# Two cross-attention layers, each followed by top-two routed experts

A Trainium2 kernel in raw Bass, and a series of changes to it. Each change is traced through the code, then its result is given.

The kernel takes 32 sequences in eight chunks of four through two layers of normalisation, cross-attention, residual and experts. Each engine runs its own program over the same numbered slots: in a slot the PE scores four heads of one sequence and later turns, sums and projects older ones, while preparation of later chunks and routing of finished chunks are placed at the offsets in `NEAR`, `FAR` and `POST`. Semaphores with running counts order the engines. `Waits` drops a wait whose count its engine has already waited for. Small rings and halves hold the data in flight, and PSUM banks outside the score, turn and sum banks are handed out by `misc` together with the count that frees them.

## The inputs

The reference program's inputs, by name, type and shape:

~~~text
x: float32 [32, 128, 128]
ctx_1024: float32 [32, 120, 128]
fside_BxSxS2_0: float32 [32, 128, 120]
mask_BxSxS2_ik1: int32 [32, 128, 120]
mask_1x1xSxS2_bk1: bool [1, 1, 128, 120]
g_xattn: float32 [2]
g_ffn: float32 [2]
L0_xattn_wq_k: float32 [128, 128]
L0_xattn_wq_b: float32 [128]
L0_xattn_wk_k: float32 [128, 128]
L0_xattn_wk_b: float32 [128]
L0_xattn_wv_k: float32 [128, 128]
L0_xattn_wv_b: float32 [128]
L0_xattn_wo_k: float32 [128, 128]
L0_xattn_wo_b: float32 [128]
L0_ffn_Wg: float32 [128, 8]
L0_ffn_W1: float32 [8, 128, 512]
L0_ffn_b1: float32 [8, 512]
L0_ffn_W2: float32 [8, 512, 128]
L0_ffn_b2: float32 [8, 128]
L1_xattn_w_q: float32 [128, 128]
L1_xattn_b_q: float32 [128]
L1_xattn_w_k: float32 [128, 128]
L1_xattn_b_k: float32 [128]
L1_xattn_w_v: float32 [128, 128]
L1_xattn_b_v: float32 [128]
L1_xattn_w_o: float32 [128, 128]
L1_xattn_b_o: float32 [128]
L1_ffn_Wg: float32 [8, 128]
L1_ffn_W1: float32 [8, 512, 128]
L1_ffn_b1: float32 [8, 512]
L1_ffn_Wo: float32 [128, 256]
L1_ffn_bo: float32 [128]
~~~

## The kernel

This version passes the check below. Parts that the changes do not touch are left out, as marked.

~~~python
from contextlib import ExitStack
import concourse.bass as bass
from concourse import mybir
B, S, S2, D = 32, 128, 120, 128
H = 16
DH = D // H
E = 8
HID0 = 512
HID1 = 256
TOPK = 2
TOKENS = B * S
CAP = -(-TOKENS * TOPK * 105 // (E * 100))
SLOTS = E * CAP
CB = 4
NCH = B // CB
CT = CB * S
CK = CB * S2
RING = 3
RING_Y = 8
PAIRS = H // 2
HALF = 64
SLOT_ROWS = 6 * DH
SPARE = HALF - SLOT_ROWS
EPS_LN = 1e-5
EPS_GATE = 1e-9
SCALE = 1.0 / float(DH) ** 0.5
NEG_ADD = -998244352.0
NEG_SET = -float(2 ** 100)
SKIP = float(2 ** 20)
ALU = mybir.AluOpType
ACT = mybir.ActivationFunctionType
# ... lines 32 to 37 left out
AX_X = mybir.AxisListType.X
RING_O = 8
RING_E = 4
NC0 = HID0 // 128
GW = 3 * 128
GROUPS = [(a, min(GW, CAP - a)) for a in range(0, CAP, GW)]
NG = len(GROUPS)
JOBS = [(e, a, w) for e in range(E) for a, w in GROUPS]
NJ = len(JOBS)
LAG_TURN, LAG_INV, LAG_ROWS, LAG_SUM, LAG_O = 3, 6, 8, 9, 11
ROUTE_STEPS = 26
WEIGH_STEPS = 17
PAIRS_E = E // 2
R_UP, R_SG, R_GA, R_ACC = 3, 3, 4, 3
UNITS = B * PAIRS_E
class Waits:
    def __init__(self, eng):
        self.eng, self.stood = eng, {}
    def wait_ge(self, sem, value):
        if value > self.stood.get(sem.name, 0):
            self.stood[sem.name] = value
            self.eng.wait_ge(sem, value)
def start_slot(P):
    return {1: 0, 2: 5}.get(P, 16 * (P - 2))
NEAR = dict(k_project=0, k_take=1, k_part0=1, k_left0=1, k_part1=2, k_left1=2, k_out=(1, 2, 3), k_fetch=12,
            stat=0, power=1, norm=3, turn=4, turned=5, bias=8,
            q_project=5, q_take=6, q_part0=6, q_left0=6, q_part1=7, q_left1=7, q_out=(6, 7, 8), q_fetch=12)
FAR = dict(k_project=0, k_take=1, k_part0=2, k_left0=3, k_part1=3, k_left1=4, k_out=(5, 7, 9), k_fetch=16,
           stat=0, power=1, norm=4, turn=12, turned=13, bias=14,
           q_project=16, q_take=17, q_part0=18, q_left0=19, q_part1=19, q_left1=20, q_out=(21, 23, 25), q_fetch=28)
def prep_at(P):
    return NEAR if P == 1 else FAR
POST = dict(stat=0, power=1, norm=4, turn=12, turned=13, gate=16, logits=17, top=18, one_hot=19, exp=20,
            ranks=23, take_ranks=24, positions=25, slots=27, send=28, weigh=24, add_bo=29)
def out_slot(c):
    return 4 * (CB * c + CB - 1) + LAG_O
OUT = dict(project=2, add=4)
def after_slot(j):
    return out_slot(j) + OUT["add"] + 1
SLOTS_MAIN = out_slot(NCH - 1) + 1
SLOTS_ALL = after_slot(NCH - 1) + POST["send"] + CB * TOPK + 1
def step_count(n, k):
    return n * ROUTE_STEPS + k if n < NCH else NCH * ROUTE_STEPS + (n - NCH) * WEIGH_STEPS + k
def flamingo(nc, t, out, scratch):
    top = ExitStack()
    def sem(name):
        return top.enter_context(nc.semaphore(name))
    def sems(name, n):
        return [sem(f"{name}{k}_") for k in range(n)]
    def sb(stack, name, shape, dt=F32):
        return stack.enter_context(nc.sbuf_tensor(name, shape, dt))
# ... lines 89 to 114 left out
    ps = top.enter_context(nc.psum_tensor("psum", [128, 8, 512], F32))
# ... lines 116 to 141 left out
            def buf(name, shape, dt=F32):
                return sb(stack, f"{name}{l}", shape, dt)
# ... lines 144 to 188 left out
    def laid(flat, dt, lo, n, width):
        return flat.bitcast(dt)[:, lo:lo + n * width].rearrange("p (s n) -> p s n", s=n)
# ... lines 191 to 194 left out
    S_BANKS, T_BANKS, BANK_AV = (0, 1, 2), (3, 4), 5
    H_BANKS, TURN_BANKS, Y_BANKS = (0, 1, 2, 3), (4, 5), (6, 7)
    A_BANKS, B_BANKS = (0, 1, 2), (3, 4, 5)
# ... lines 198 to 232 left out
    def group_rows(n):
        full_, part_ = divmod(JOBS[n][2], 128)
        return full_, part_
# ... lines 236 to 245 left out
    def ln_slot(who, n):
        return 0 if who == 0 else 1 + n % 2
    def split_of(k, C):
        width = CK if k else CT
        return full[:, k, 0:width], parts[:, k, :, 0:width], (k_out if k else q_out), (k_part if k else q_part), (k_left if k else q_left)
# ... lines 251 to 254 left out
    def row_behind(w, lag, at):
        i, p = divmod(w, PAIRS_E)
        return i - lag if p == at and 0 <= i - lag < B else None
    def tensor_program(pe):
# ... lines 259 to 269 left out
        def turn_rows(who, n):
            bank = misc(("T", who, n), ln_Tout[who], n + 1)
            on.wait_ge(ld_first, 96)
            on.wait_ge(ln_norm[who], CB * (n + 1))
            for b in range(CB):
                ins = pe.transpose(bank[:, b * S:(b + 1) * S], xn[:, ln_slot(who, n), b, :], ident[:, :])
            ins.then_inc(ln_T[who], 1)
# ... lines 277 to 309 left out
        def turn_exps(l, i, r):
            G = 4 * (l * B + i) + r
# ... lines 312 to 328 left out
        def turn_inverse(l, i):
            U = l * B + i
# ... lines 331 to 333 left out
        def out_project(l, c):
            C = l * NCH + c
            bank = misc(("o", C), x_new, C + 1)
            on.wait_ge(o_T, CB * (C + 1))
            for b in range(CB):
                ins = pe.matmul(bank[:, b * D:(b + 1) * D], atts[l].oT[:, (CB * c + b) % RING_O, :], wo[:, l, :], start=True, stop=True)
            ins.then_inc(mm_o, 1)
        def gate_logits(n):
            bank = misc(("gate", n), rt, step_count(n, 1))
            on.wait_ge(ln_Tout[1], n + 1)
            for b in range(CB):
                ins = pe.matmul(bank[:, b * E:(b + 1) * E], xnT[:, 1, b * S:(b + 1) * S], wg[:, n // NCH, :], start=True, stop=True)
            ins.then_inc(mm_gate, 1)
        def ranks(n):
            bank = misc(("rank", n), rt, step_count(n, 10))
            on.wait_ge(run0, 2)
            on.wait_ge(rt, step_count(n, 8))
            for b in range(CB):
                srcs = [(tri_b, oh_b[:, b, :])] + [(ones_b, oh_b[:, j, :]) for j in range(b)] + [(ones_b, run_b[:, :])]
                for s_, (lhs, rhs) in enumerate(srcs):
                    ins = pe.matmul(bank[:, b * E:(b + 1) * E], lhs, rhs, start=(s_ == 0), stop=(s_ == len(srcs) - 1))
            ins.then_inc(mm_rank, 1)
        def behind(l, s):
            for P in range(1, NCH + 2):
                o, at = s - start_slot(P), prep_at(P)
                if o == at["k_project"] and (l == 0 or 1 < P < NCH):
                    project_k(l * NCH + P)
                if o == at["turn"] and P < NCH:
                    turn_rows(0, l * NCH + P)
                if o == at["q_project"] and P < NCH:
                    project_q(l * NCH + P)
            for j in range(NCH):
                o, n = s - after_slot(j), l * NCH + j
                if s - out_slot(j) == OUT["project"]:
                    out_project(l, j)
                if o == POST["turn"]:
                    turn_rows(1, n)
                if o == POST["gate"]:
                    gate_logits(n)
                if o == POST["ranks"] and l == 0:
                    ranks(n)
        def attention(l):
            if l == 0:
                project_k(0)
            turn_rows(0, l * NCH)
            project_q(l * NCH)
            if l == 0:
                project_v(0)
            for s in range(SLOTS_MAIN):
                i, r = divmod(s, 4)
                if i < B:
                    scores(l, i, r)
                if 0 <= s - LAG_TURN < 4 * B:
                    turn_exps(l, *divmod(s - LAG_TURN, 4))
                if (s - LAG_ROWS) % 4 == 0 and 0 <= s - LAG_ROWS < 4 * B:
                    turn_inverse(l, (s - LAG_ROWS) // 4)
                if (s - LAG_SUM) % 4 == 0 and 0 <= s - LAG_SUM < 4 * B:
                    weighted_sums(l, (s - LAG_SUM) // 4)
                if s % 16 == 12 and s // 16 + 1 < NCH:
                    project_v(l * NCH + s // 16 + 1)
                behind(l, s)
# ... lines 395 to 486 left out
    def scalar_program(act):
        on = Waits(act)
        def take_turned(who, n):
            on.wait_ge(ln_T[who], n + 1)
            if who == 0:
                on.wait_ge(mm_q, n)
            else:
                on.wait_ge(mm_gate, n)
            if who and n >= NCH:
                on.wait_ge(not_last_done, 1)
                on.wait_ge(xT_out, 16 * (n - NCH))
                act.activation(xTs[:, :], ps[:, bank_of[("T", who, n)], :], ACT.Identity, bias=ident[:, D - 1:D], scale=not_last[:, 0:1]).then_inc(f_xT, 1)
            act.copy(xnT[:, who, :], ps[:, bank_of[("T", who, n)], :]).then_inc(ln_Tout[who], 1)
        def take_projected(k, C):
            l = C // NCH
            f, p, dram_out, part, left = split_of(k, C)
            on.wait_ge(mm_k if k else mm_q, C + 1)
            on.wait_ge(cols_done, 2)
            on.wait_ge(left, 2 * C)
            act.activation(f, ps[:, bank_of[("k" if k else "q", C)], 0:CK if k else CT], ACT.Identity, bias=cols[:, 2 * l + k:2 * l + k + 1],
                           scale=1.0 if k else SCALE).then_inc(k_proj if k else q_proj, 1)
        def part0(k, C):
            f, p, dram_out, part, left = split_of(k, C)
            on.wait_ge(k_proj if k else q_proj, C + 1)
            on.wait_ge(dram_out, 48 * C)
            act.copy(p[:, 0, :], f).then_inc(part, 1)
# ... lines 513 to 516 left out
        def exps(l, i, r):
            U = l * B + i
            G = 4 * U + r
            on.wait_ge(row_max, G + 1)
            on.wait_ge(turned, G - RING_E + 1)
            on.wait_ge(inverse, U - 1)
            for u in range(4):
                h = 4 * r + u
# ... lines 525 to 527 left out
        def take_exps(l, i, r):
            U = l * B + i
            on.wait_ge(turned, 4 * U + r + 1)
            on.wait_ge(av, U - 1)
            act.copy(atts[l].expT[:, i % 2, 4 * r:4 * r + 4, :], ps[0:S2, T_BANKS[(4 * U + r) % 2], :].rearrange("p (h q) -> p h q", h=4)).then_inc(taken_a, 1)
        def take_inverse(l, i):
            U = l * B + i
            on.wait_ge(inv_T, U + 1)
            on.wait_ge(o_T, U - 1)
            act.copy(atts[l].rden[:, i % 2, :], ps[:, bank_of[("i", U)], 0:S]).then_inc(inv_rows, 1)
        def early(l, s):
            if (s - LAG_ROWS) % 4 == 1 and 0 < s - LAG_ROWS < 4 * B:
# ... lines 540 to 543 left out
                    take_projected(1, C)
                if P < NCH and o == at["turned"]:
                    take_turned(0, C)
                if P < NCH and o == at["q_take"]:
                    take_projected(0, C)
            for j in range(NCH):
                if s - after_slot(j) == POST["turned"]:
                    take_turned(1, l * NCH + j)
        def behind(l, s):
            for P in range(1, NCH + 2):
                o, C, at = s - start_slot(P), l * NCH + P, prep_at(P)
                if (l == 0 or 1 < P < NCH) and o == at["k_part0"]:
                    part0(1, C)
                if P < NCH and o == at["q_part0"]:
                    part0(0, C)
            for j in range(NCH):
                o, n = s - after_slot(j), l * NCH + j
                if l == 0 and o == POST["exp"]:
                    on.wait_ge(rt, step_count(n, 7))
                    act.activation(gate_e[:, 1, :], gate_e[:, 0, :], ACT.Exp).then_inc(r_exp, 1)
                if l == 1 and o == POST["exp"]:
                    on.wait_ge(rt, step_count(n, 8))
                    act.activation(cw[:, 1], cw[:, 0], ACT.Exp).then_inc(c_exp, 1)
                    act.activation(csum[:, 1, :], csum[:, 0, :], ACT.Exp).then_inc(c_exp, 1)
        def attention(l):
            if l == 0:
                take_projected(1, 0)
                part0(1, 0)
            take_turned(0, l * NCH)
            if l == 0:
                make_gates()
            take_projected(0, l * NCH)
            part0(0, l * NCH)
            for s in range(SLOTS_MAIN):
                i, r = divmod(s, 4)
                early(l, s)
                if l == 1 and r == (LAG_TURN + 3) % 4 and 0 <= s - LAG_TURN < 4 * B:
                    take_exps(l, *divmod(s - LAG_TURN, 4))
                if i < B:
                    exps(l, i, r)
                behind(l, s)
# ... lines 585 to 589 left out
        def e_gelus(n):
# ... lines 591 to 593 left out
            for q in range(NC0):
                on.wait_ge(e_up, NC0 * n + q + 1)
                act.activation(hT[:, n % 2, q, 0:w], ps[:, H_BANKS[q], 0:w], ACT.Gelu_apprx_tanh, bias=b1[:, e_, q:q + 1]).then_inc(e_gelu, 1)
        def experts0():
            e_high(0)
# ... lines 599 to 611 left out
        def expert1(w):
# ... lines 613 to 628 left out
            if i_turn is not None:
                on.wait_ge(f_turn, i_turn + 1)
                on.wait_ge(f_out, i_turn - 1)
                act.copy(gT[:, i_turn % 2, :], ps[:, bank_of[("turn", i_turn)], 0:2 * S]).then_inc(f_gT, 1)
        attention(0)
        for s in range(SLOTS_MAIN, SLOTS_ALL):
# ... lines 635 to 644 left out
    def vector_program(dve):
        on = Waits(dve)
        def stat_rows(who, n, l, c):
            st, m_v = stats[:, who], mv[:, who]
            if who == 0:
                wait_x(on, l, c)
            else:
                on.wait_ge(x_new, l * NCH + c + 1)
            on.wait_ge(ln_aggr[who], CB * n)
            for b in range(CB):
                dve.bn_stats(st[:, b, :], x[:, c * CB + b, :]).then_inc(ln_stats[who], 1)
            on.wait_ge(ln_stats[who], CB * (n + 1))
            on.wait_ge(ln_norm[who], CB * n)
            for b in range(CB):
                dve.bn_aggr(m_v[:, b, :], st[:, b, :]).then_inc(ln_aggr[who], 1)
        def take_v(C):
            l = C // NCH
            on.wait_ge(mm_v, C + 1)
            on.wait_ge(v_spread, CB * (C - 1))
            dve.tensor_tensor(v_rows[:, C % 2], ps[0:S2, bank_of[("v", C)], :].rearrange("p (b d) -> p b d", b=CB),
                              bv[0:S2, l:l + 1, :].broadcast_to([S2, CB, D]), ALU.add).then_inc(v_done, 1)
        def maxima(l, i, r):
            U = l * B + i
            G = 4 * U + r
# ... lines 669 to 672 left out
        def take_exps(l, i, r):
            U, (c, b) = l * B + i, divmod(i, CB)
            dst, src = atts[l].expT[:, i % 2, 4 * r:4 * r + 4, :], ps[0:S2, T_BANKS[(4 * U + r) % 2], :].rearrange("p (h q) -> p h q", h=4)
            on.wait_ge(turned, 4 * U + r + 1)
            on.wait_ge(av, U - 1)
            if l == 0:
                on.wait_ge(group_in[c % 2], 16 * (c // 2 + 1))
                dve.tensor_tensor(dst, src, att0.gT[:, c % 2, b:b + 1, :].broadcast_to([S2, 4, S]), ALU.mult).then_inc(taken_v, 1)
            else:
                dve.tensor_copy(dst, src).then_inc(taken_v, 1)
        def invert(l, i):
            U = l * B + i
            on.wait_ge(exp_done, 4 * U + 4)
            dve.reciprocal(atts[l].inv[:, i % 2, :], atts[l].den[:, i % 2, :]).then_inc(inverse, 1)
        def spread_inverse(l, i):
            U = l * B + i
            on.wait_ge(inverse, U + 1)
            on.wait_ge(inv_T, U - 1)
            dve.tensor_copy(atts[l].invs[:, i % 2], atts[l].inv[:, i % 2, :].rearrange("p (h o) -> p h o", o=1).broadcast_to([S, H, DH])).then_inc(inv_spread, 1)
        def scale(l, i):
            U = l * B + i
            on.wait_ge(av, U + 1)
            on.wait_ge(mm_o, l * NCH + i // CB - 1)
            on.wait_ge(inv_rows, U + 1)
            dve.tensor_tensor(atts[l].oT[:, i % RING_O, :], ps[:, BANK_AV, 0:S], atts[l].rden[:, i % 2, :], ALU.mult).then_inc(o_T, 1)
        def add_out(l, c):
            C = l * NCH + c
            xs = x[:, c * CB:(c + 1) * CB, :]
            on.wait_ge(mm_o, C + 1)
            on.wait_ge(x_bias, CB * (C + 1))
            dve.scalar_tensor_tensor(xs, ps[:, bank_of[("o", C)], :].rearrange("p (b d) -> p b d", b=CB), tg_x[:, l:l + 1], xs, ALU.mult, ALU.add).then_inc(x_new, 1)
        def take_logits(n):
            on.wait_ge(mm_gate, n + 1)
            on.wait_ge(rt, step_count(n, 0))
            dve.tensor_copy(lg[:], ps[:, bank_of[("gate", n)], 0:CB * E].rearrange("p (b e) -> p b e", b=CB)).then_inc(rt, 1)
        def top_two(n):
            on.wait_ge(rt, step_count(n, 1))
            for b in range(CB):
                ins = dve.max(mx8[:, b, :], lg[:, b, :])
            ins.then_inc(rt, 1)
            on.wait_ge(rt, step_count(n, 2))
            for b in range(CB):
                ins = dve.max_index(ix8[:, b, :], mx8[:, b, :], lg[:, b, :])
            ins.then_inc(rt, 1)
        def one_hot(n):
            on.wait_ge(rt, step_count(n, 3))
            dve.tensor_copy(ixf[:], ix8[:, :, 0:TOPK].rearrange("p b k -> p k b")).then_inc(rt, 1)
            on.wait_ge(rt, step_count(n, 4))
            on.wait_ge(ld_w, 128)
            for j in range(TOPK):
                dve.tensor_tensor(oh[:, j], iota8[:].rearrange("p (o e) -> p o e", o=1).broadcast_to([S, CB, E]),
                                  ixf[:, j, :].rearrange("p (b o) -> p b o", o=1).broadcast_to([S, CB, E]), ALU.is_equal).then_inc(rt, 1)
        def choose_sum(n):
            dve.tensor_tensor(gate_e[:, 0, :], mx8[:, :, 1], mx8[:, :, 0], ALU.subtract).then_inc(rt, 1)
            on.wait_ge(rt, step_count(n, 6))
            dve.tensor_tensor(oh_b[:], oh[:, 0], oh[:, 1], ALU.add).then_inc(rt, 1)
        def take_ranks(n):
            on.wait_ge(mm_rank, n + 1)
            for j in range(TOPK):
                dve.tensor_tensor(prod[:, j], oh[:, j], ps[:, bank_of[("rank", n)], 0:CB * E].rearrange("p (b e) -> p b e", b=CB), ALU.mult).then_inc(rt, 1)
        def positions(n):
            on.wait_ge(rt, step_count(n, 10))
            dve.tensor_reduce(pos[:], prod[:], AX_X, ALU.add).then_inc(rt, 1)
            dve.tensor_reduce(tot_f[:], oh_b[:].rearrange("p b e -> p e b"), AX_X, ALU.add).then_inc(rt, 1)
            on.wait_ge(r_exp, n + 1)
            dve.tensor_scalar(gate_e[:, 2, :], gate_e[:, 1, :], 1.0, None, ALU.add).then_inc(rt, 1)
            on.wait_ge(rt, step_count(n, 11))
            dve.tensor_scalar(keep[:], pos[:], float(CAP), None, ALU.is_lt).then_inc(rt, 1)
            dve.scalar_tensor_tensor(dest[:], ixf[:], float(CAP), pos[:], ALU.mult, ALU.add).then_inc(rt, 1)
            on.wait_ge(rt, step_count(n, 12))
            dve.tensor_tensor(run_f[:], run_f[:], tot_f[:], ALU.add).then_inc(rt, 1)
            on.wait_ge(rt, step_count(n, 13))
            dve.reciprocal(gate_e[:, 0, :], gate_e[:, 2, :]).then_inc(rt, 1)
        def top_exponents(c):
            n = NCH + c
            dve.tensor_tensor(cw[:, 0], lg[:], mx8[:, :, 0:1].broadcast_to([S, CB, E]), ALU.subtract).then_inc(rt, 1)
            on.wait_ge(rt, step_count(n, 0))
            dve.tensor_tensor(csum[:, 0, :], mx8[:, :, 1], mx8[:, :, 0], ALU.subtract).then_inc(rt, 1)
        def combination(c):
            n = NCH + c
            second = csum[:, 1, :].rearrange("p (b o) -> p b o", o=1).broadcast_to([S, CB, E])
            inverse = csum[:, 3, :].rearrange("p (b o) -> p b o", o=1).broadcast_to([S, CB, E])
            on.wait_ge(c_exp, 2 * c + 2)
            dve.tensor_reduce(csum[:, 2, :], cw[:, 1], AX_X, ALU.add).then_inc(rt, 1)
            on.wait_ge(rt, step_count(n, 9))
            dve.scalar_tensor_tensor(csum[:, 2, :], csum[:, 2, :], EPS_GATE, csum[:, 1, :], ALU.mult, ALU.add).then_inc(rt, 1)
            on.wait_ge(rt, step_count(n, 10))
            dve.tensor_scalar(csum[:, 2, :], csum[:, 2, :], 1.0, None, ALU.add).then_inc(rt, 1)
            on.wait_ge(rt, step_count(n, 11))
            dve.reciprocal(csum[:, 3, :], csum[:, 2, :]).then_inc(rt, 1)
            dve.tensor_tensor(cw[:, 2], oh[:, 1], second, ALU.mult).then_inc(rt, 1)
            on.wait_ge(rt, step_count(n, 13))
            dve.tensor_tensor(cw[:, 3], cw[:, 2], oh[:, 0], ALU.add).then_inc(rt, 1)
            on.wait_ge(rt, step_count(n, 14))
            dve.tensor_tensor(comb[:, c], cw[:, 3], inverse, ALU.mult).then_inc(rt, 1)
            on.wait_ge(rt, step_count(n, 15))
            dve.tensor_reduce(csum[:, 0, :], comb[:, c], AX_X, ALU.add).then_inc(rt, 1)
        def add_y(i):
            on.wait_ge(gather[i % RING_Y], 32 * (i // RING_Y + 1))
            dve.scalar_tensor_tensor(x[:, i, :], got[:, i % RING_Y, 0, :], slot_w[:, 0, i:i + 1], x[:, i, :], ALU.mult, ALU.add).then_inc(combine, 1)
            on.wait_ge(combine, 2 * i + 1)
            dve.scalar_tensor_tensor(x[:, i, :], got[:, i % RING_Y, 1, :], slot_w[:, 1, i:i + 1], x[:, i, :], ALU.mult, ALU.add).then_inc(combine, 1)
        def early(l, s):
            if 0 < s < 16 * NCH and s % 16 == 13 and s // 16 + 1 < NCH:
                take_v(l * NCH + s // 16 + 1)
            for c in range(NCH):
                if s - out_slot(c) == OUT["add"]:
                    add_out(l, c)
                if s - after_slot(c) == POST["logits"]:
                    take_logits(l * NCH + c)
                if l == 0 and s - after_slot(c) == POST["take_ranks"]:
                    take_ranks(c)
        def behind(l, s):
            for P in range(1, NCH):
                o, C, at = s - start_slot(P), l * NCH + P, prep_at(P)
                if l == 1 and P == 2 and -5 <= o < -1:
                    add_y(CB * P + o + 5)
                if l == 1 and P > 2 and o in (-8, -6, -4, -2):
                    add_y(CB * P + (o + 8) // 2)
                if o == at["stat"]:
                    stat_rows(0, C, l, P)
            for j in range(NCH):
                o, n = s - after_slot(j), l * NCH + j
                if o == POST["stat"]:
                    stat_rows(1, n, l, j)
                if o == POST["top"]:
                    top_two(n)
                if o == POST["one_hot"]:
                    one_hot(n)
                    if l == 0:
                        choose_sum(n)
                    else:
                        top_exponents(j)
                if l == 0:
                    if o == POST["positions"]:
                        positions(n)
                else:
                    if o == POST["weigh"]:
                        combination(j)
        def attention(l):
            for s in range(SLOTS_MAIN):
                i, r = divmod(s, 4)
                early(l, s)
                if i < B:
                    maxima(l, i, r)
                if (s - LAG_INV) % 4 == 0 and 0 <= s - LAG_INV < 4 * B:
                    invert(l, (s - LAG_INV) // 4)
                if 0 <= s - LAG_TURN < 4 * B and (l == 0 or (s - LAG_TURN) % 4 < 3):
                    take_exps(l, *divmod(s - LAG_TURN, 4))
                if (s - LAG_INV) % 4 == 0 and 0 <= s - LAG_INV < 4 * B:
                    spread_inverse(l, (s - LAG_INV) // 4)
                if (s - LAG_O) % 4 == 0 and 0 <= s - LAG_O < 4 * B:
                    scale(l, (s - LAG_O) // 4)
                behind(l, s)
        def split_low0(e_):
            on.wait_ge(ld_e[min(e_, 1)], 32)
            on.wait_ge(e_up, NC0 * NG * (e_ - 1))
            dve.tensor_copy(w1h[:, e_ % 2], w1[:, e_]).then_inc(e_w, 1)
            on.wait_ge(e_w, 2 * e_ + 1)
            dve.tensor_tensor(w1l[:, e_ % 2], w1[:, e_], w1h[:, e_ % 2].bitcast(F32), ALU.subtract).then_inc(e_w, 1)
        def e_low(n):
            w = JOBS[n][2]
            on.wait_ge(e_T_high, n + 1)
            dve.tensor_tensor(xel[:, n % 2, 0:w], ps[:, TURN_BANKS[n % 2], 0:w], xeh[:, n % 2, 0:w].bitcast(F32), ALU.subtract).then_inc(e_T_low, 1)
        def e_take(n):
            e_, a, w = JOBS[n]
# ... lines 839 to 858 left out
        def low_weights(e_):
            on.wait_ge(f_wh, e_ + 1)
            dve.tensor_tensor(vl[:, e_, :], vw[:, e_, :], vh[:, e_, :].bitcast(F32), ALU.subtract).then_inc(f_wl, 1)
        def low_rows(c):
            on.wait_ge(f_xh, c + 1)
            dve.tensor_tensor(xl[:, c % 2, :], xT1[:, c % 2, :], xh[:, c % 2, :].bitcast(F32), ALU.subtract).then_inc(f_xl, 1)
# ... lines 865 to 912 left out
        on.wait_ge(ld_bo1, 16)
        dve.tensor_scalar(vbo[:], vbo[:], tg_f[:, 1:2], None, ALU.mult).then_inc(vbo_done, 1)
        dve.tensor_scalar(not_last[:], ident[:, D - 1:D], -1.0, 1.0, ALU.mult, ALU.add).then_inc(not_last_done, 1)
        for i in range(CB):
            add_y(i)
# ... lines 918 to 927 left out
    def gpsimd_program(pool):
        on = Waits(pool)
        def clear_ring(r):
            pool.memset(kop[:, r].rearrange("p a b c -> p (a b c)").bitcast(U32), 0).then_inc(kop_zero, 1)
        def powers(who, n):
            r_s, m_v = rs[:, who], mv[:, who]
            on.wait_ge(const, 1)
            on.wait_ge(ln_aggr[who], CB * (n + 1))
            on.wait_ge(ln_norm[who], CB * n)
            pool.tensor_scalar(r_s[:, 4, :], m_v[:, :, 1], EPS_LN, None, ALU.add).then_inc(ln_pow[who], 1)
            on.wait_ge(ln_pow[who], 2 * n + 1)
            pool.tensor_tensor(r_s[:, 0, :], r_s[:, 4, :], half_c[:, :], ALU.pow).then_inc(ln_pow[who], 1)
            y, t_, r, m_r = (r_s[:, j, :] for j in range(4))
            on.wait_ge(ln_pow[who], 2 * n + 2)
            pool.tensor_tensor(t_, y, y, ALU.mult).then_inc(ln_rstd[who], 1)
            on.wait_ge(ln_rstd[who], 6 * n + 1)
            pool.tensor_tensor(t_, r_s[:, 4, :], t_, ALU.mult).then_inc(ln_rstd[who], 1)
            on.wait_ge(ln_rstd[who], 6 * n + 2)
            pool.tensor_scalar(t_, t_, -0.5, 1.5, ALU.mult, ALU.add).then_inc(ln_rstd[who], 1)
            on.wait_ge(ln_rstd[who], 6 * n + 3)
            pool.tensor_tensor(r, t_, y, ALU.mult).then_inc(ln_rstd[who], 1)
            on.wait_ge(ln_rstd[who], 6 * n + 4)
            pool.tensor_scalar(t_, m_v[:, :, 0], -1.0, None, ALU.mult).then_inc(ln_rstd[who], 1)
            on.wait_ge(ln_rstd[who], 6 * n + 5)
            pool.tensor_tensor(m_r, t_, r, ALU.mult).then_inc(ln_rstd[who], 1)
        def normalise_rows(who, n, c):
            slot, r_s = ln_slot(who, n), rs[:, who]
            on.wait_ge(ln_rstd[who], 6 * (n + 1))
            if who == 0:
                on.wait_ge(ln_T[0], n)
            elif n < NCH:
                on.wait_ge(scatter[n % 2], 128 * (n // 2))
            else:
                on.wait_ge(scatter[n % 2], 128 * (NCH // 2))
                on.wait_ge(ln_T[1], n - 1)
            for b in range(CB):
                pool.tensor_scalar(xn[:, slot, b, :], x[:, c * CB + b, :], r_s[:, 2, b:b + 1], r_s[:, 3, b:b + 1], ALU.mult, ALU.add).then_inc(ln_norm[who], 1)
        def spread_v(l, i):
            U, (c, b) = l * B + i, divmod(i, CB)
            dst, v = vx[:, i % 2, :], v_rows[:, c % 2, b, :]
            on.wait_ge(v_done, l * NCH + c + 1)
            on.wait_ge(spread0, 1)
            on.wait_ge(av, U - 1)
            pool.tensor_copy(bass.AP(dst.tensor, dst.offset, [list(dst.ap[0]), [128, 4], [40, 4], [1, DH]]), v.rearrange("p (j g d) -> p j g d", j=4, g=4)).then_inc(v_spread, 1)
        def left0(k, C):
            f, p, dram_out, part, left = split_of(k, C)
            on.wait_ge(part, 2 * C + 1)
            pool.tensor_tensor(f, f, p[:, 0, :], ALU.subtract).then_inc(left, 1)
        def part1(k, C):
            f, p, dram_out, part, left = split_of(k, C)
            on.wait_ge(left, 2 * C + 1)
            pool.tensor_copy(p[:, 1, :], f).then_inc(part, 1)
        def left1(k, C):
            f, p, dram_out, part, left = split_of(k, C)
            on.wait_ge(part, 2 * C + 2)
            pool.tensor_tensor(p[:, 2, :], f, p[:, 1, :], ALU.subtract).then_inc(left, 1)
        def add_bias(C):
            l, c = divmod(C, NCH)
            on.wait_ge(ln_norm[0], CB * (C + 1))
            on.wait_ge(bo_done, 2)
            for b in range(CB):
                pool.tensor_tensor(x[:, c * CB + b, :], x[:, c * CB + b, :], bo[:, l, :], ALU.add).then_inc(x_bias, 1)
        def masks(c):
            on.wait_ge(mask_in, 16 * (c + 1))
            on.wait_ge(score, 16 * (c - 1))
            pool.tensor_scalar(att0.neg[:, c % 2], att0.m_in[:], -NEG_ADD, NEG_ADD, ALU.mult, ALU.add).then_inc(neg_done, 1)
        def one_mask():
            on.wait_ge(mask_in, 16 * (NCH + 1))
            pool.tensor_scalar(att1.neg[:, 0, 0, :], att1.m_in[:], NEG_SET, None, ALU.mult).then_inc(neg_done, 1)
        def slots(n):
            sl = slice(n * CB, (n + 1) * CB)
            on.wait_ge(rt, step_count(n, 17))
            pool.tensor_scalar(slot_get[:, :, sl], dest[:], float(SLOTS - 1), None, ALU.min).then_inc(rt, 1)
            pool.tensor_scalar(tmp[:], keep[:], -SKIP, SKIP, ALU.mult, ALU.add).then_inc(rt, 1)
            pool.tensor_copy(run_b[:], run_f[:]).then_inc(rt, 1)
            pool.tensor_tensor(gate_e[:, 1, :], gate_e[:, 1, :], gate_e[:, 0, :], ALU.mult).then_inc(rt, 1)
            on.wait_ge(rt, step_count(n, 19))
            pool.tensor_tensor(tmp[:], dest[:], tmp[:], ALU.add).then_inc(rt, 1)
            on.wait_ge(rt, step_count(n, 22))
            pool.tensor_copy(slot_put[:, :, sl], tmp[:]).then_inc(rt, 1)
            on.wait_ge(rt, step_count(n, 23))
            pool.tensor_scalar(tmp[:], keep[:], tg_f[:, 0:1], None, ALU.mult).then_inc(rt, 1)
            on.wait_ge(rt, step_count(n, 24))
            for j in range(TOPK):
                pool.tensor_tensor(slot_w[:, j, sl], gate_e[:, j, :], tmp[:, j, :], ALU.mult).then_inc(rt, 1)
        def send(c, m):
            b, j = divmod(m, TOPK)
            on.wait_ge(rt, step_count(c, 23))
            on.wait_ge(zeroed, 16 * -(-SLOTS // 1024))
            pool.indirect_dma_start(scratch["xe"][:, :], bass.IndirectOffsetOnAxis(slot_put[:, j, c * CB + b:c * CB + b + 1], 0),
                                    xn[:, ln_slot(1, c), b, :], None, bounds_check=SLOTS - 1, oob_is_err=False).then_inc(scatter[c % 2], 16)
        def add_bo(c):
            n = NCH + c
            on.wait_ge(rt, step_count(n, 16))
            on.wait_ge(ln_norm[1], CB * (n + 1))
            on.wait_ge(vbo_done, 1)
            xs = x[:, c * CB:(c + 1) * CB, :]
            pool.tensor_tensor(bo_part[:], vbo[:].rearrange("p (o d) -> p o d", o=1).broadcast_to([S, CB, D]),
                               csum[:, 0, :].rearrange("p (b o) -> p b o", o=1).broadcast_to([S, CB, D]), ALU.mult).then_inc(bo_part_done, 1)
            on.wait_ge(bo_part_done, c + 1)
            pool.tensor_tensor(xs, xs, bo_part[:], ALU.add).then_inc(rt, 1)
        def bring(i, j):
            wait_y_out(on, NJ)
            on.wait_ge(rt, step_count(NCH - 1, ROUTE_STEPS))
            on.wait_ge(combine, 2 * (i - RING_Y) + 2)
            pool.indirect_dma_start(got[:, i % RING_Y, j, :], None, scratch["y"][:, :], bass.IndirectOffsetOnAxis(slot_get[:, j, i:i + 1], 0),
                                    bounds_check=SLOTS - 1, oob_is_err=True).then_inc(gather[i % RING_Y], 16)
        def behind(l, s):
            for P in range(1, NCH + 2):
                o, C, at = s - start_slot(P), l * NCH + P, prep_at(P)
                ahead = 16 if P == 3 else 22
                if l == 1 and 2 < P < NCH and 0 <= o + ahead < TOPK * CB:
                    bring(CB * P + (o + ahead) // 2, o % 2)
                if l == 0 or 1 < P < NCH:
                    if o == at["k_left0"]:
                        left0(1, C)
                    if o == at["k_part1"]:
                        part1(1, C)
                    if o == at["k_left1"]:
                        left1(1, C)
                if P < NCH:
                    if o == at["power"]:
                        powers(0, C)
                    if o == at["norm"]:
                        normalise_rows(0, C, P)
                    if o == at["q_left0"]:
                        left0(0, C)
                    if o == at["q_part1"]:
                        part1(0, C)
                    if o == at["q_left1"]:
                        left1(0, C)
                    if o == at["bias"]:
                        add_bias(C)
            if l == 1 and s % 8 == 4 and s // 8 < E:
                less_last(s // 8)
            if l == 0 and s == 0:
                clear_ring(2)
            if l == 0 and s % 16 == 2 and s // 16 + 1 < NCH:
                masks(s // 16 + 1)
            for j in range(NCH):
                o = s - after_slot(j)
                if o == POST["power"]:
                    powers(1, l * NCH + j)
                if o == POST["norm"]:
                    normalise_rows(1, l * NCH + j, j)
                if l == 0 and o == POST["slots"]:
                    slots(j)
                if l == 1 and o == POST["add_bo"]:
                    add_bo(j)
                if l == 0 and 0 <= o - POST["send"] < CB * TOPK:
                    send(j, o - POST["send"])
        def attention(l):
            for s in range(SLOTS_MAIN):
                i, r = divmod(s, 4)
                if r == 0 and 0 <= i - 1 < B:
                    spread_v(l, i - 1)
                behind(l, s)
        def less_last(e_):
            on.wait_ge(ld_f1, 32)
            on.wait_ge(ld_last[e_ % 2], 16 * (e_ // 2 + 1))
            pool.tensor_tensor(vw[:, e_, :], vw[:, e_, :], vlast[:, e_ % 2, :], ALU.subtract).then_inc(f_less, 1)
        def expert1(w):
            i, c, b, p = of_unit(w)
# ... lines 1091 to 1140 left out
    def sync_program(sp):
        on = Waits(sp)
        def load_rows(k, c0, c1):
            sp.dma_start(x[:, c0 * CB:c1 * CB, :], t["x"][:, c0 * CB:c1 * CB, :]).then_inc(ld_rows[k], 16)
            sp.dma_start(ctxT[:, c0 * CK:c1 * CK], t["ctxT"][:, c0 * CK:c1 * CK]).then_inc(ld_rows[k], 16)
# ... lines 1146 to 1166 left out
        def ring_free(C):
            on.wait_ge(score, 16 * (C - RING + 1))
# ... lines 1169 to 1176 left out
        def fetch_k(C):
            r, c = C % RING, C % NCH
            ring_free(C)
            on.wait_ge(k_out, 48 * (C + 1))
            on.wait_ge(kop_zero, r + 1)
            for i in range(2):
                sp.dma_start(kop[HALF * i:HALF * i + SLOT_ROWS, r, :, i, :],
                             k_dram[c].rearrange("(t i d) s n -> i (d s) t n", i=2, d=DH)[i]).then_inc(k_in[r], 16)
        def load_masks(c):
            sl = slice(c * CB, (c + 1) * CB)
            on.wait_ge(neg_done, c)
            sp.dma_start(att0.m_in[:], t["mask0"][:, sl, :]).then_inc(mask_in, 16)
        def load_group(c):
            on.wait_ge(taken_v, 4 * CB * (c - 1))
            sp.dma_start(att0.gT[:, c % 2], t["groupT"][:, c * CB:(c + 1) * CB, :]).then_inc(group_in[c % 2], 16)
# ... lines 1192 to 1196 left out
        def last_row(e_):
            on.wait_ge(f_less, e_ - 1)
            sp.dma_start(vlast[:, e_ % 2, :], t["f1_w1"][D - 1, e_].partition_broadcast(D)).then_inc(ld_last[e_ % 2], 16)
        def bias_row(e_):
            on.wait_ge(f_less, e_ + 1)
            sp.dma_start(vw[D - 1:D, e_, :], t["f1_b1"][e_:e_ + 1, :]).then_inc(ld_b1, 16)
        def send_xT(c):
            on.wait_ge(f_xT, c + 1)
            sp.dma_start(scratch["xT"][c], xTs[:, :]).then_inc(xT_out, 16)
        def fetch_xT(c):
            on.wait_ge(xT_out, 16 * (c + 1))
            on.wait_ge(f_xh, c - 1)
            on.wait_ge(f_xl, c - 1)
            sp.dma_start(xT1[:, c % 2, :], scratch["xT"][c]).then_inc(xT_in[c % 2], 16)
        def behind(l, s):
            for c in range(NCH):
                if l == 1 and s - after_slot(c) == POST["turned"] + 1:
                    send_xT(c)
                    if c < 2:
                        fetch_xT(c)
            if l == 0 and s == 0:
                load_rows(1, 2, NCH)
            if l == 0 and s >= 16 and s - 16 < -(-SLOTS // 1024):
                zero_slots(s - 16)
            for P in range(1, NCH + 2):
                o, C, at = s - start_slot(P), l * NCH + P, prep_at(P)
                with_k, with_q = l == 0 or 1 < P < NCH, P < NCH
                if with_k and o in at["k_out"]:
                    parts_out(1, C, at["k_out"].index(o))
                if with_q and o in at["q_out"]:
                    parts_out(0, C, at["q_out"].index(o))
                if with_q and o == at["q_fetch"]:
                    fetch_q(C)
                if with_k and o == at["k_fetch"]:
                    fetch_k(C)
            if l == 0 and s // 16 + 1 < NCH:
                if s == 0:
                    load_masks(1)
                if s % 16 == 6 and s // 16 + 2 < NCH:
                    load_masks(s // 16 + 2)
                if s % 16 == 12:
                    load_group(s // 16 + 1)
            if l == 1 and s % 8 == 0 and 0 < s // 8 <= E:
                bias_row(s // 8 - 1)
                if s // 8 + 1 < E:
                    last_row(s // 8 + 1)
        def store(i, n):
            on.wait_ge(f_x, i + n)
            sp.dma_start(out[:, i:i + n, :], x[:, i:i + n, :]).then_inc(out_sem, 16)
# ... lines 1246 to 1251 left out
        def attention(l):
            for s in range(SLOTS_MAIN):
                behind(l, s)
# ... lines 1255 to 1335 left out
def kernel(**inputs):
# ... lines 1337 to 1346 left out
    arrays = {
# ... lines 1348 to 1371 left out
        "iota8": c(np.tile(np.arange(E), (128, 1))).astype(f),
# ... lines 1373 to 1376 left out
    t = {k: nc.dram_tensor(f"in_{k}", v.shape, mb.dt.from_np(v.dtype), kind="ExternalInput").ap() for k, v in arrays.items()}
    out = nc.dram_tensor("out_x", (S, B, D), F32, kind="ExternalOutput").ap()
    scratch = {
        "q": nc.dram_tensor("scratch_q", (NCH, D, 6, CT), BF16, kind="Internal").ap(),
        "k": nc.dram_tensor("scratch_k", (NCH, D, 6, CK), BF16, kind="Internal").ap(),
        "xe": nc.dram_tensor("scratch_xe", (SLOTS, D), F32, kind="Internal").ap(),
        "xT": nc.dram_tensor("scratch_xT", (NCH, D, CT), F32, kind="Internal").ap(),
        "y": nc.dram_tensor("scratch_y", (SLOTS, D), F32, kind="Internal").ap(),
# ... lines 1385 to 1389 left out
~~~

## The check

Each version is built for the chip and then run in the instruction-level simulator with its race detector on. The run must end, and the outputs must be finite and agree with the reference within bounds. A version can fail by a data race (a PSUM bank conflict among them), a semaphore race, a deadlock, NaN or inf, wrong values, a read of memory that it has not written, or a refusal by the build. The simulator fills memory that was never written with NaN and refuses most reads of bytes that still belong to an earlier tile.

## Change 1, to the kernel above

~~~diff
--- before.py
+++ after.py
@@ -44,7 +44,7 @@
 NG = len(GROUPS)
 JOBS = [(e, a, w) for e in range(E) for a, w in GROUPS]
 NJ = len(JOBS)
-LAG_TURN, LAG_INV, LAG_ROWS, LAG_SUM, LAG_O = 3, 6, 8, 9, 11
+LAG_TURN, LAG_INV, LAG_ROWS, LAG_SUM, LAG_O = 3, 6, 8, 9, 10
 ROUTE_STEPS = 26
 WEIGH_STEPS = 17
 PAIRS_E = E // 2
@@ -63,15 +63,15 @@
             stat=0, power=1, norm=3, turn=4, turned=5, bias=8,
             q_project=5, q_take=6, q_part0=6, q_left0=6, q_part1=7, q_left1=7, q_out=(6, 7, 8), q_fetch=12)
 FAR = dict(k_project=0, k_take=1, k_part0=2, k_left0=3, k_part1=3, k_left1=4, k_out=(5, 7, 9), k_fetch=16,
-           stat=0, power=1, norm=4, turn=12, turned=13, bias=14,
-           q_project=16, q_take=17, q_part0=18, q_left0=19, q_part1=19, q_left1=20, q_out=(21, 23, 25), q_fetch=28)
+           stat=0, power=2, norm=5, turn=10, turned=11, bias=10,
+           q_project=14, q_take=15, q_part0=16, q_left0=17, q_part1=17, q_left1=18, q_out=(19, 21, 23), q_fetch=26)
 def prep_at(P):
     return NEAR if P == 1 else FAR
-POST = dict(stat=0, power=1, norm=4, turn=12, turned=13, gate=16, logits=17, top=18, one_hot=19, exp=20,
-            ranks=23, take_ranks=24, positions=25, slots=27, send=28, weigh=24, add_bo=29)
+POST = dict(stat=0, power=2, norm=5, turn=10, turned=11, gate=14, logits=15, top=16, one_hot=17, exp=18,
+            ranks=21, take_ranks=22, positions=23, slots=24, send=26, weigh=22, add_bo=23)
 def out_slot(c):
     return 4 * (CB * c + CB - 1) + LAG_O
-OUT = dict(project=2, add=4)
+OUT = dict(project=1, add=2)
 def after_slot(j):
     return out_slot(j) + OUT["add"] + 1
 SLOTS_MAIN = out_slot(NCH - 1) + 1
@@ -819,8 +819,6 @@
                     invert(l, (s - LAG_INV) // 4)
                 if 0 <= s - LAG_TURN < 4 * B and (l == 0 or (s - LAG_TURN) % 4 < 3):
                     take_exps(l, *divmod(s - LAG_TURN, 4))
-                if (s - LAG_INV) % 4 == 0 and 0 <= s - LAG_INV < 4 * B:
-                    spread_inverse(l, (s - LAG_INV) // 4)
                 if (s - LAG_O) % 4 == 0 and 0 <= s - LAG_O < 4 * B:
                     scale(l, (s - LAG_O) // 4)
                 behind(l, s)
@@ -937,22 +935,18 @@
             pool.tensor_scalar(r_s[:, 4, :], m_v[:, :, 1], EPS_LN, None, ALU.add).then_inc(ln_pow[who], 1)
             on.wait_ge(ln_pow[who], 2 * n + 1)
             pool.tensor_tensor(r_s[:, 0, :], r_s[:, 4, :], half_c[:, :], ALU.pow).then_inc(ln_pow[who], 1)
-            y, t_, r, m_r = (r_s[:, j, :] for j in range(4))
+            y, t_, r = (r_s[:, j, :] for j in range(3))
             on.wait_ge(ln_pow[who], 2 * n + 2)
             pool.tensor_tensor(t_, y, y, ALU.mult).then_inc(ln_rstd[who], 1)
-            on.wait_ge(ln_rstd[who], 6 * n + 1)
+            on.wait_ge(ln_rstd[who], 4 * n + 1)
             pool.tensor_tensor(t_, r_s[:, 4, :], t_, ALU.mult).then_inc(ln_rstd[who], 1)
-            on.wait_ge(ln_rstd[who], 6 * n + 2)
+            on.wait_ge(ln_rstd[who], 4 * n + 2)
             pool.tensor_scalar(t_, t_, -0.5, 1.5, ALU.mult, ALU.add).then_inc(ln_rstd[who], 1)
-            on.wait_ge(ln_rstd[who], 6 * n + 3)
+            on.wait_ge(ln_rstd[who], 4 * n + 3)
             pool.tensor_tensor(r, t_, y, ALU.mult).then_inc(ln_rstd[who], 1)
-            on.wait_ge(ln_rstd[who], 6 * n + 4)
-            pool.tensor_scalar(t_, m_v[:, :, 0], -1.0, None, ALU.mult).then_inc(ln_rstd[who], 1)
-            on.wait_ge(ln_rstd[who], 6 * n + 5)
-            pool.tensor_tensor(m_r, t_, r, ALU.mult).then_inc(ln_rstd[who], 1)
         def normalise_rows(who, n, c):
             slot, r_s = ln_slot(who, n), rs[:, who]
-            on.wait_ge(ln_rstd[who], 6 * (n + 1))
+            on.wait_ge(ln_rstd[who], 4 * (n + 1))
             if who == 0:
                 on.wait_ge(ln_T[0], n)
             elif n < NCH:
@@ -961,7 +955,7 @@
                 on.wait_ge(scatter[n % 2], 128 * (NCH // 2))
                 on.wait_ge(ln_T[1], n - 1)
             for b in range(CB):
-                pool.tensor_scalar(xn[:, slot, b, :], x[:, c * CB + b, :], r_s[:, 2, b:b + 1], r_s[:, 3, b:b + 1], ALU.mult, ALU.add).then_inc(ln_norm[who], 1)
+                pool.tensor_scalar(xn[:, slot, b, :], x[:, c * CB + b, :], mv[:, who, b, 0:1], r_s[:, 2, b:b + 1], ALU.subtract, ALU.mult).then_inc(ln_norm[who], 1)
         def spread_v(l, i):
             U, (c, b) = l * B + i, divmod(i, CB)
             dst, v = vx[:, i % 2, :], v_rows[:, c % 2, b, :]
@@ -969,6 +963,11 @@
             on.wait_ge(spread0, 1)
             on.wait_ge(av, U - 1)
             pool.tensor_copy(bass.AP(dst.tensor, dst.offset, [list(dst.ap[0]), [128, 4], [40, 4], [1, DH]]), v.rearrange("p (j g d) -> p j g d", j=4, g=4)).then_inc(v_spread, 1)
+        def spread_inverse(l, i):
+            U = l * B + i
+            on.wait_ge(inverse, U + 1)
+            on.wait_ge(inv_T, U - 1)
+            pool.tensor_copy(atts[l].invs[:, i % 2], atts[l].inv[:, i % 2, :].rearrange("p (h o) -> p h o", o=1).broadcast_to([S, H, DH])).then_inc(inv_spread, 1)
         def left0(k, C):
             f, p, dram_out, part, left = split_of(k, C)
             on.wait_ge(part, 2 * C + 1)
@@ -1062,7 +1061,7 @@
                 less_last(s // 8)
             if l == 0 and s == 0:
                 clear_ring(2)
-            if l == 0 and s % 16 == 2 and s // 16 + 1 < NCH:
+            if l == 0 and s % 16 == 12 and s // 16 + 1 < NCH:
                 masks(s // 16 + 1)
             for j in range(NCH):
                 o = s - after_slot(j)
@@ -1079,8 +1078,10 @@
         def attention(l):
             for s in range(SLOTS_MAIN):
                 i, r = divmod(s, 4)
-                if r == 0 and 0 <= i - 1 < B:
-                    spread_v(l, i - 1)
+                if r == 1 and i < B:
+                    spread_v(l, i)
+                if (s - LAG_INV) % 4 == 0 and 0 <= s - LAG_INV < 4 * B:
+                    spread_inverse(l, (s - LAG_INV) // 4)
                 behind(l, s)
         def less_last(e_):
             on.wait_ge(ld_f1, 32)
@@ -1230,10 +1231,8 @@
                 if with_k and o == at["k_fetch"]:
                     fetch_k(C)
             if l == 0 and s // 16 + 1 < NCH:
-                if s == 0:
-                    load_masks(1)
-                if s % 16 == 6 and s // 16 + 2 < NCH:
-                    load_masks(s // 16 + 2)
+                if s % 16 == 8:
+                    load_masks(s // 16 + 1)
                 if s % 16 == 12:
                     load_group(s // 16 + 1)
             if l == 1 and s % 8 == 0 and 0 < s // 8 <= E:
~~~

The change rewrites the slot timetables, moves `spread_inverse` from the vector program to the gpsimd program, issues `spread_v` and the masks at new slots, and shortens the `powers` and `normalise_rows` arithmetic. Two things are to be checked: whether `spread_inverse` has read `inv` before `invert` rewrites that half two units later, and whether no wait depends on work queued behind it in the new slot order.

`invert` for unit U+2, in DVE slot 4i+14, waits only for `exp_done`. In slot 4i+10 the same queue runs `scale` for U, which waits for `inv_rows` U+1. `take_inverse` raises that after `inv_T` U+1, the count of the PE's reads of `invs`. The copy into `invs` has one signal, `.then_inc(inv_spread, 1)`, which moves to the Pool unchanged. The DVE therefore stands behind the Pool's read of `inv`.

`spread_inverse` in Pool slot 4i+6 needs `invert` of DVE slot 4i+6 and a turn from PE slot 4i. `spread_v` in slot 4i+1 needs `av` U-1, the sums of PE slot 4i+1, whose own `spread_v` ran in Pool slot 4i-7. `masks(c)` in slot 16(c-1)+12 needs the load of SP slot 16(c-1)+8 and scores from slots below 16(c-1).

`slots` (24) follows `positions` (23). A chunk's `send` calls end at offset 33, and the `normalise_rows` counting them comes at 32+5 = 37. `mv`, now read there, is rewritten only after `ln_norm` CB*n. In the timetables each bank from `misc` is freed by an ACT or DVE step one slot after its user, as in `turn` 10 and `turned` 11, `gate` 14 and `logits` 15, or `project` 1 and `add` 2. Each of these waits looks back or across one slot, and none closes a circle.

Verdict: it passes the check.

Result: the version passed the check.

## Change 2, on top of change 1

~~~diff
--- before.py
+++ after.py
@@ -683,12 +683,8 @@
         def invert(l, i):
             U = l * B + i
             on.wait_ge(exp_done, 4 * U + 4)
+            on.wait_ge(inv_spread, U - 1)
             dve.reciprocal(atts[l].inv[:, i % 2, :], atts[l].den[:, i % 2, :]).then_inc(inverse, 1)
-        def spread_inverse(l, i):
-            U = l * B + i
-            on.wait_ge(inverse, U + 1)
-            on.wait_ge(inv_T, U - 1)
-            dve.tensor_copy(atts[l].invs[:, i % 2], atts[l].inv[:, i % 2, :].rearrange("p (h o) -> p h o", o=1).broadcast_to([S, H, DH])).then_inc(inv_spread, 1)
         def scale(l, i):
             U = l * B + i
             on.wait_ge(av, U + 1)
@@ -1034,9 +1030,8 @@
         def behind(l, s):
             for P in range(1, NCH + 2):
                 o, C, at = s - start_slot(P), l * NCH + P, prep_at(P)
-                ahead = 16 if P == 3 else 22
-                if l == 1 and 2 < P < NCH and 0 <= o + ahead < TOPK * CB:
-                    bring(CB * P + (o + ahead) // 2, o % 2)
+                if l == 1 and 2 < P < NCH and -16 <= o < -8:
+                    bring(CB * P + (o + 16) // 2, o % 2)
                 if l == 0 or 1 < P < NCH:
                     if o == at["k_left0"]:
                         left0(1, C)
~~~

The change makes `invert` wait on `inv_spread`, deletes the vector program's `spread_inverse`, and gives every `bring` in `behind` the same eight-slot window. Two things are to be checked: whether `inv_spread` can reach `U - 1` without needing the `invert` that waits for it, and whether each `bring` finds its `got` slot released through `combine` and is queued so that the matching `add_y` can proceed.

`invert` for unit U stands in DVE slot 4i+6, and `inv_spread` U-1 counts the copies through unit U-2. That last copy is `spread_inverse(l, i - 2)` in Pool slot 4i-2. It needs `inverse` U-1, raised by the `invert` of DVE slot 4i-2, and `inv_T` U-3, a turn of PE slot 4i-8. Both lie ahead of the waiting `invert`. The deleted function has no caller in the vector program, so `inv_spread` still rises once per unit, from the Pool.

For P = 3 the window of `bring` is unchanged. For each P, `bring(4P+k, j)` falls in Pool slots 16(P-3)+2k and the next. It waits for `combine` 2(i-8)+2, both additions of `add_y(i-8)`. For P = 4 these are `add_y(8)` to `add_y(11)` in DVE slots 0 to 3, against brings in slots 16 to 23. For P = 5 they stand in slots 8 to 14, against 32 to 39.

The matching `add_y(4P+k)` is in DVE slot 16(P-3)+8+2k, seven slots behind its second bring. Two DMAs of 16 make the 32 per row that `gather` must show.

Verdict: it passes the check.

Result: the version passed the check.

## Change 3, on top of change 2

~~~diff
--- before.py
+++ after.py
@@ -654,9 +654,20 @@
             for b in range(CB):
                 dve.bn_stats(st[:, b, :], x[:, c * CB + b, :]).then_inc(ln_stats[who], 1)
             on.wait_ge(ln_stats[who], CB * (n + 1))
-            on.wait_ge(ln_norm[who], CB * n)
+            on.wait_ge(ln_rstd[who], 4 * n)
             for b in range(CB):
                 dve.bn_aggr(m_v[:, b, :], st[:, b, :]).then_inc(ln_aggr[who], 1)
+        def rstd(who, n):
+            r_s, m_v = rs[:, who], mv[:, who]
+            y, t_, r, m_r = (r_s[:, j, :] for j in range(4))
+            on.wait_ge(ln_pow[who], 2 * n + 2)
+            dve.tensor_tensor(t_, y, y, ALU.mult).then_inc(ln_rstd[who], 1)
+            on.wait_ge(ln_rstd[who], 4 * n + 1)
+            dve.scalar_tensor_tensor(t_, r_s[:, 4, :], -0.5, t_, ALU.mult, ALU.mult).then_inc(ln_rstd[who], 1)
+            on.wait_ge(ln_rstd[who], 4 * n + 2)
+            dve.scalar_tensor_tensor(r, t_, 1.5, y, ALU.add, ALU.mult).then_inc(ln_rstd[who], 1)
+            on.wait_ge(ln_rstd[who], 4 * n + 3)
+            dve.scalar_tensor_tensor(m_r, m_v[:, :, 0], -1.0, r, ALU.mult, ALU.mult).then_inc(ln_rstd[who], 1)
         def take_v(C):
             l = C // NCH
             on.wait_ge(mm_v, C + 1)
@@ -739,6 +750,22 @@
             dve.tensor_tensor(run_f[:], run_f[:], tot_f[:], ALU.add).then_inc(rt, 1)
             on.wait_ge(rt, step_count(n, 13))
             dve.reciprocal(gate_e[:, 0, :], gate_e[:, 2, :]).then_inc(rt, 1)
+        def slots(n):
+            sl = slice(n * CB, (n + 1) * CB)
+            on.wait_ge(rt, step_count(n, 15))
+            dve.tensor_scalar(slot_get[:, :, sl], dest[:], float(SLOTS - 1), None, ALU.min).then_inc(rt, 1)
+            dve.tensor_scalar(tmp[:], keep[:], -SKIP, SKIP, ALU.mult, ALU.add).then_inc(rt, 1)
+            on.wait_ge(rt, step_count(n, 16))
+            dve.tensor_copy(run_b[:], run_f[:]).then_inc(rt, 1)
+            on.wait_ge(rt, step_count(n, 17))
+            dve.tensor_tensor(gate_e[:, 1, :], gate_e[:, 1, :], gate_e[:, 0, :], ALU.mult).then_inc(rt, 1)
+            on.wait_ge(rt, step_count(n, 19))
+            dve.tensor_tensor(slot_put[:, :, sl], dest[:], tmp[:], ALU.add).then_inc(rt, 1)
+            on.wait_ge(rt, step_count(n, 22))
+            dve.tensor_scalar(tmp[:], keep[:], tg_f[:, 0:1], None, ALU.mult).then_inc(rt, 1)
+            on.wait_ge(rt, step_count(n, 23))
+            for j in range(TOPK):
+                dve.tensor_tensor(slot_w[:, j, sl], gate_e[:, j, :], tmp[:, j, :], ALU.mult).then_inc(rt, 1)
         def top_exponents(c):
             n = NCH + c
             dve.tensor_tensor(cw[:, 0], lg[:], mx8[:, :, 0:1].broadcast_to([S, CB, E]), ALU.subtract).then_inc(rt, 1)
~~~

The change makes `stat_rows` wait on `ln_rstd` instead of `ln_norm` before `bn_aggr`, and adds definitions of `rstd` and `slots` to the vector program. Two things are to be checked: whether `normalise_rows` has finished reading `mv` for one chunk before `bn_aggr` rewrites it for the next, and whether `ln_rstd` and `rt` receive exactly the increments that their waits count.

`ln_rstd[who]` 4n marks the end of `powers` for chunk n-1, while `normalise_rows` of n-1 reads `mv[:, who, b, 0:1]` after it. The order comes through the PE, where `turn_rows` waits for that chunk's `ln_norm`. For `who` 0 the turns of chunks 1, 2 and 3 are in PE slots 4, 15 and 26, and the next `stat_rows` in DVE slots 5, 16 and 32. There `take_exps` comes first, waiting for `turned` of the same slot, queued behind `turn_rows`. The Trainium skill's TensorE page says matmuls complete in program order. Chunk 0 turns before the loop, ahead of the scores that `maxima` needs in slot 0.

For `who` 1, `stat_rows` in slot 16j+25 needs `x_new`. `add_out` raises it after `mm_o` from PE slot 16j+23, behind the earlier chunk's `turn_rows` in slot 16j+19. The reads of `mv` are finished in both cases.

The vector program's `behind` and `attention` call neither `rstd` nor the new `slots`, and unchanged lines could not name them. `powers` alone gives `ln_rstd` four per chunk. `rt` gets 17 from the DVE and 9 from the Pool, which is `ROUTE_STEPS`.

Verdict: it passes the check.

Result: the version passed the check.

## Change 4, to the kernel above

~~~diff
--- before.py
+++ after.py
@@ -69,13 +69,17 @@
     return NEAR if P == 1 else FAR
 POST = dict(stat=0, power=1, norm=4, turn=12, turned=13, gate=16, logits=17, top=18, one_hot=19, exp=20,
             ranks=23, take_ranks=24, positions=25, slots=27, send=28, weigh=24, add_bo=29)
+TIGHT = dict(stat=0, power=1, norm=2, turn=5, turned=6, gate=9, logits=10, top=10, one_hot=11, exp=12,
+             ranks=14, take_ranks=15, positions=15, slots=16, send=17, weigh=15, add_bo=18)
+def post_at(j):
+    return POST if j < 5 else TIGHT
 def out_slot(c):
     return 4 * (CB * c + CB - 1) + LAG_O
 OUT = dict(project=2, add=4)
 def after_slot(j):
     return out_slot(j) + OUT["add"] + 1
 SLOTS_MAIN = out_slot(NCH - 1) + 1
-SLOTS_ALL = after_slot(NCH - 1) + POST["send"] + CB * TOPK + 1
+SLOTS_ALL = after_slot(NCH - 1) + TIGHT["send"] + CB * TOPK + 1
 def step_count(n, k):
     return n * ROUTE_STEPS + k if n < NCH else NCH * ROUTE_STEPS + (n - NCH) * WEIGH_STEPS + k
 def flamingo(nc, t, out, scratch):
@@ -366,11 +370,11 @@
                 o, n = s - after_slot(j), l * NCH + j
                 if s - out_slot(j) == OUT["project"]:
                     out_project(l, j)
-                if o == POST["turn"]:
+                if o == post_at(j)["turn"]:
                     turn_rows(1, n)
-                if o == POST["gate"]:
+                if o == post_at(j)["gate"]:
                     gate_logits(n)
-                if o == POST["ranks"] and l == 0:
+                if o == post_at(j)["ranks"] and l == 0:
                     ranks(n)
         def attention(l):
             if l == 0:
@@ -547,7 +551,7 @@
                 if P < NCH and o == at["q_take"]:
                     take_projected(0, C)
             for j in range(NCH):
-                if s - after_slot(j) == POST["turned"]:
+                if s - after_slot(j) == post_at(j)["turned"]:
                     take_turned(1, l * NCH + j)
         def behind(l, s):
             for P in range(1, NCH + 2):
@@ -558,10 +562,10 @@
                     part0(0, C)
             for j in range(NCH):
                 o, n = s - after_slot(j), l * NCH + j
-                if l == 0 and o == POST["exp"]:
+                if l == 0 and o == post_at(j)["exp"]:
                     on.wait_ge(rt, step_count(n, 7))
                     act.activation(gate_e[:, 1, :], gate_e[:, 0, :], ACT.Exp).then_inc(r_exp, 1)
-                if l == 1 and o == POST["exp"]:
+                if l == 1 and o == post_at(j)["exp"]:
                     on.wait_ge(rt, step_count(n, 8))
                     act.activation(cw[:, 1], cw[:, 0], ACT.Exp).then_inc(c_exp, 1)
                     act.activation(csum[:, 1, :], csum[:, 0, :], ACT.Exp).then_inc(c_exp, 1)
@@ -778,9 +782,9 @@
             for c in range(NCH):
                 if s - out_slot(c) == OUT["add"]:
                     add_out(l, c)
-                if s - after_slot(c) == POST["logits"]:
+                if s - after_slot(c) == post_at(c)["logits"]:
                     take_logits(l * NCH + c)
-                if l == 0 and s - after_slot(c) == POST["take_ranks"]:
+                if l == 0 and s - after_slot(c) == post_at(c)["take_ranks"]:
                     take_ranks(c)
         def behind(l, s):
             for P in range(1, NCH):
@@ -793,21 +797,21 @@
                     stat_rows(0, C, l, P)
             for j in range(NCH):
                 o, n = s - after_slot(j), l * NCH + j
-                if o == POST["stat"]:
+                if o == post_at(j)["stat"]:
                     stat_rows(1, n, l, j)
-                if o == POST["top"]:
+                if o == post_at(j)["top"]:
                     top_two(n)
-                if o == POST["one_hot"]:
+                if o == post_at(j)["one_hot"]:
                     one_hot(n)
                     if l == 0:
                         choose_sum(n)
                     else:
                         top_exponents(j)
                 if l == 0:
-                    if o == POST["positions"]:
+                    if o == post_at(j)["positions"]:
                         positions(n)
                 else:
-                    if o == POST["weigh"]:
+                    if o == post_at(j)["weigh"]:
                         combination(j)
         def attention(l):
             for s in range(SLOTS_MAIN):
@@ -1066,16 +1070,16 @@
                 masks(s // 16 + 1)
             for j in range(NCH):
                 o = s - after_slot(j)
-                if o == POST["power"]:
+                if o == post_at(j)["power"]:
                     powers(1, l * NCH + j)
-                if o == POST["norm"]:
+                if o == post_at(j)["norm"]:
                     normalise_rows(1, l * NCH + j, j)
-                if l == 0 and o == POST["slots"]:
+                if l == 0 and o == post_at(j)["slots"]:
                     slots(j)
-                if l == 1 and o == POST["add_bo"]:
+                if l == 1 and o == post_at(j)["add_bo"]:
                     add_bo(j)
-                if l == 0 and 0 <= o - POST["send"] < CB * TOPK:
-                    send(j, o - POST["send"])
+                if l == 0 and 0 <= o - post_at(j)["send"] < CB * TOPK:
+                    send(j, o - post_at(j)["send"])
         def attention(l):
             for s in range(SLOTS_MAIN):
                 i, r = divmod(s, 4)
@@ -1210,7 +1214,7 @@
             sp.dma_start(xT1[:, c % 2, :], scratch["xT"][c]).then_inc(xT_in[c % 2], 16)
         def behind(l, s):
             for c in range(NCH):
-                if l == 1 and s - after_slot(c) == POST["turned"] + 1:
+                if l == 1 and s - after_slot(c) == post_at(c)["turned"] + 1:
                     send_xT(c)
                     if c < 2:
                         fetch_xT(c)
~~~

The change adds a shorter timetable, `TIGHT`, for the work after attention and uses it in place of `POST` for chunks 5 and later. Two things are to be checked: whether `take_logits` can get its `rt` count while the previous chunk's steps still follow `POST`, and whether every `send` that `normalise_rows` awaits through `scatter` is queued ahead of that wait.

`take_logits(5)` is in DVE slot 108+10 = 118 and waits for `rt` 130, all 26 steps of chunk 4. Those end with `slots(4)` in Pool slot 92+27 = 119, which needs `positions(4)` from DVE slot 117. Nothing there lies behind `take_logits(5)`, so this place closes no circle.

`normalise_rows(1, 5, 5)` stands in Pool slot 108+2 = 110 and waits for `scatter[1]` at 128*(5//2) = 256. Chunk 1 gives 8 × 16 = 128. Chunk 3 still follows `POST`, so its sends occupy slots 76+28 = 104 to 111. In slot 110 the loop over `j` issues `send(3, 6)` before it reaches `j` = 5, which makes seven sends and 112. `scatter[1]` stops at 240.

The missing 16 belong to `send(3, 7)` in slot 111, on the Pool's own queue behind the wait. That queue is strict FIFO by the Trainium skill's PSUM page, so the Pool waits for itself. `turn_rows(1, 5)` in PE slot 113 then lacks `ln_norm[1]` 24, and the other engines run dry. Chunk 6 has the same fault against chunk 4's sends, sixteen slots later.

Verdict: it deadlocks.

Result: the version deadlocked.

~~~text
DeadlockException: Deadlock detected!
simulate(): machine quiescent with 47 timeline(s) still parked — deadlock:
  core 0 I-10299: parked on SemWait { wait: SyncWait { sync_type: semaphore, id: 149, ant_name: Some("score"), wait_mode: sem_ge_imm, wait_value: Some(115), wait_reg: None }, receive_overhead_ns: 7 }
  core 0 I-10301: parked on DeviceAcquire { device: Engine { engine: DVE, component: WAIT_STAGE }, role: OTHER, parts: DeviceParts { mask: 65535, mode: 0 } }
  core 0 I-10303: parked on DeviceAcquire { device: Engine { engine: DVE, component: WAIT_STAGE }, role: OTHER, parts: DeviceParts { mask: 65535, mode: 0 } }
  core 0 I-10305: parked on DeviceAcquire { device: Engine { engine: DVE, component: WAIT_STAGE }, role: OTHER, parts: DeviceParts { mask: 65535, mode: 0 } }
[cut]
~~~
